# A change to a kernel

A Trainium2 kernel in raw Bass. Each change is traced through the code before it is run; then its result is given, and at the end why.

## The reference

~~~python
import numpy as np
import jax
import jax.numpy as jnp
def _softmax(x, axis=-1):
    return jax.nn.softmax(x, axis=axis)
def _gelu(x):
    return jax.nn.gelu(x, approximate=True)
def _silu(x):
    return jax.nn.silu(x)
def _sigmoid(x):
    return jax.nn.sigmoid(x)
def _layernorm(x, axis=-1, eps=1e-05):
    m = jnp.mean(x, axis=axis, keepdims=True)
    v = jnp.var(x, axis=axis, keepdims=True)
    return (x - m) / jnp.sqrt(v + eps)
def _scatter_add(tgt, idx, src, axis=0):
    return tgt.at[idx].add(src)
def _segment_sum(src, seg, n):
    return jax.ops.segment_sum(src, seg, n)
kernel_name = 'mk_adj_preln_d1_adj_r2_48ab88'
def setup_inputs(seed: int=0):
    np.random.seed(seed)
    _w = jnp.asarray
    def _rec_inputs():
        import jax
        import jax.numpy as jnp
        _gk = jax.random.key(seed)
        x = -0.0005207 + 1.001 * jax.random.normal(jax.random.fold_in(_gk, 1), (8192, 128), jnp.float32)
        _w = (1.0 + jnp.arange(8192, dtype=jnp.float32)) ** (-0.5)
        _w = _w / _w.mean()
        _pij = jnp.clip(0.00195312 * _w[:, None] * _w[None, :], 0.0, 1.0)
        _a = jax.random.uniform(jax.random.fold_in(_gk, 2), (8192, 8192)) < _pij
        adj = _a.astype(jnp.int32)
        return (x, adj)
    x, adj = _rec_inputs()
    def _L0_gnn_setup():
        import jax, jax.numpy as jnp
        import numpy as np
        ALPHA = 0.2
        NEG_INF = -9000000000000000.0
        key = jax.random.key(seed)
        k1, k2, k3, k4 = jax.random.split(key, 4)
        N, F_in, F_out = (4096, 128, 128)
        x = jax.random.normal(k1, (N, F_in), dtype=jnp.float32)
        adj = jax.random.randint(k2, (N, N), 0, 2, dtype=jnp.int32)
        W = jax.random.normal(k3, (F_in, F_out), dtype=jnp.float32) * (1.0 / np.sqrt(F_in))
        a = jax.random.normal(k4, (2 * F_out, 1), dtype=jnp.float32) * 0.05
        return {'x': x, 'adj': adj, 'W': W, 'a': a}
    _L0_gnn_all = _L0_gnn_setup()
    _L0_gnn_in = {k: v for k, v in _L0_gnn_all.items() if k in ('W', 'a')}
    del _L0_gnn_all
    return {'x': x, 'adj': adj, 'L0_gnn_W': _L0_gnn_in['W'], 'L0_gnn_a': _L0_gnn_in['a']}
def reference(x, adj, L0_gnn_W, L0_gnn_a):
    import jax
    import jax.numpy as jnp
    def _L0_gnn_ref(x, adj, W, a):
        import jax, jax.numpy as jnp
        import numpy as np
        ALPHA = 0.2
        NEG_INF = -9000000000000000.0
        h = x @ W
        F_out = h.shape[1]
        a1 = a[:F_out, 0]
        a2 = a[F_out:, 0]
        s1 = h @ a1
        s2 = h @ a2
        e = jax.nn.leaky_relu(s1[:, None] + s2[None, :], negative_slope=ALPHA)
        scores = jnp.where(adj > 0, e, NEG_INF)
        attention = jax.nn.softmax(scores, axis=1)
        h_prime = attention @ h
        return jax.nn.elu(h_prime)
    h = jnp.maximum(_layernorm(x, axis=-1), 0.0)
    x = x + _L0_gnn_ref(h, adj, L0_gnn_W, L0_gnn_a)
    return x
_drawn_inputs = setup_inputs
def setup_inputs(seed=0):
    import zlib
    import numpy as np
    out = dict(_drawn_inputs(seed))
    spreads = {}
    factors = {}
    for name, (base, spread) in spreads.items():
        noise = np.random.default_rng([zlib.crc32(name.encode()), seed]).standard_normal(out[name].shape)
        drawn = base * np.exp(spread * noise) if base else spread * noise
        out[name] = jnp.asarray(drawn.astype(out[name].dtype))
    for name, factor in factors.items():
        out[name] = (out[name] * factor).astype(out[name].dtype)
    return out
~~~

## The kernel

This version passes the check below. Parts that the changes do not touch are left out, as marked.

~~~python
import concourse.bass as bass
from concourse import mybir
from contextlib import ExitStack
dt = mybir.dt
ALU = mybir.AluOpType
ACT = mybir.ActivationFunctionType
AX = mybir.AxisListType
ALPHA = 0.2
EPS = 1e-5
TWO, SIGN = 0x40, 0x80
EDGE = TWO | SIGN
TWO4, SIGN4 = TWO * 0x01010101, SIGN * 0x01010101
FP16_TOP = 32768.0
def build(nc, x, adj, W, a, out):
    N, F = x.shape
    P = 128
    NB = N // P
    NQ = 4
    QC = N // NQ
    NH = 2
    CC = QC // NH
    NS = 4
    NT = CC // 128
    NK = 4
    NJ = NH * NT * NK
    NI = NB // 2
    CH = 2 * NH
    R = F + 1
    UW = 2 * R + 6
    CW = CC // 4
    G = NJ // NK
    XP = 4
    GP = G // XP
# ... lines 34 to 39 left out
    with ctx:
        def sb(name, shape, d):
            return ctx.enter_context(nc.sbuf_tensor(name, shape, d))
        def bank(name):
            return ctx.enter_context(nc.psum_tensor(name, [P, 512], f32))
        def sem(name):
            return ctx.enter_context(nc.semaphore(name))
# ... lines 47 to 52 left out
        s2row = sb("s2row", [P, QC], f32)
# ... lines 54 to 58 left out
        h_bound = sb("h_bound", [P, 1], f32)
        mean_h = sb("mean_h", [P, F], f32)
# ... lines 61 to 66 left out
        ident = sb("ident", [P, P], f32)
        w_sb = sb("w_sb", [P, F], f32)
# ... lines 69 to 73 left out
        small = sb("small", [P, 20], f32)
        hn_t_high = sb("hn_t_high", [P, G // 2, NK * P], f32)
        bexp = sb("bexp", [P, 2, NJ], f32)
        bscaled = sb("bscaled", [P, 2, NJ], f32)
# ... lines 78 to 95 left out
        UVR = len(uv32)
        fallback, y, ymin, yexp, positive, xres, result = [
            hn[:, i // 2, 2 * (i % 2):2 * (i % 2) + 2, :] for i in range(7)]
        early = uv_flat[:, low_start - N:low_start].bitcast(f32)
        sel = early[:, 0:NQ * P].rearrange("p (g q a) -> p g q a", g=NQ, q=NQ)
        ln = early[:, NQ * P:NQ * P + 8 * NB].rearrange("p (i b) -> p i b", b=NB)
        stats = early[:, NQ * P + 8 * NB:NQ * P + 14 * NB].rearrange("p (b i) -> p b i", i=6)
        s_turned = early[:, NQ * P + 14 * NB:NQ * P + (14 + 8 * XP) * NB].rearrange("p (j a) -> p j a", a=32)
        s1_turned, s2_turned = s_turned[:, :, 0], s_turned[:, :, 16]
        later = NQ * P + (14 + 8 * XP) * NB
        w_t, w_sq, colmean_rep, ones = [early[:, later + P * i:later + P * (i + 1)] for i in range(4)]
        sums = uv_more[:, :, :, :].rearrange("p w k f -> p (w k f)")[:, 0:2 * R]\
            .rearrange("p (i c) -> p i c", c=R)
        edge_words = [edge[:, h, :].bitcast(u32) for h in range(NH)]
        code_words = [code[:, h, :].bitcast(u32) for h in range(NH)]
        acc_plus = [bank(f"acc_plus{i}") for i in range(2)]
        acc_minus = [bank(f"acc_minus{i}") for i in range(2)]
# ... lines 113 to 116 left out
        mean_ps = acc_minus[1][:, 0:F]
        max_ps = acc_minus[1][:, F:2 * F]
        s1b_ps = acc_minus[1][:, 512 - NS * NB:512]
        HB = 4
# ... lines 121 to 126 left out
        ident_ready = sem("ident_ready")
        ones_ready = sem("ones_ready")
        weights_step = sem("weights_step")
# ... lines 130 to 144 left out
        s2row_mm = sem("s2row_mm")
        s2_copied = sem("s2_copied")
# ... lines 147 to 150 left out
        s2max_ready = sem("s2max_ready")
        bexp_ready = sem("bexp_ready")
        aexp_ready = sem("aexp_ready")
        mean_step = sem("mean_step")
        mean_mm = sem("mean_mm")
        max_mm = sem("max_mm")
        rstd_ready = sem("rstd_ready")
        s_turned_parts = sem("s_turned_parts")
        bscaled_ready = sem("bscaled_ready")
        den_high = sem("den_high")
        den_low = sem("den_low")
        h_mm = sem("h_mm")
        uv32_ready = sem("uv32_ready")
        high_ready = sem("high_ready")
        low_pool = sem("low_pool")
        low_dve = sem("low_dve")
        edge_dve = sem("edge_dve")
        signs_ready = sem("signs_ready")
        s1_fetched = sem("s1_fetched")
        code_ready = sem("code_ready")
        code_turned = sem("code_turned")
# ... lines 172 to 176 left out
        sums_ready = sem("sums_ready")
        finish_step = sem("finish_step")
        elu_exp = sem("elu_exp")
        xres_landed = sem("xres_landed")
        result_ready = sem("result_ready")
        result_stored = sem("result_stored")
        FINISH_STEPS, HALF_STEPS = 9, 8
        POOL_GROUPS = (1, 3, 5, 7, 9, 11, 13, 15)
        DVE_EVACS = (4, 8, 9, 10, 11, 12, 13, 14, 15)
        LOW_DVE = (0, 14, 15)
        block = ctx.enter_context(nc.Block())
        def parity(n, q):
            return q % 2 if isinstance(n, int) and n == 0 else q // NH
        def half(n, q):
            return q // 2 if isinstance(n, int) and n == 0 else q % NH
        def load_first(eng, q):
            for s in range(NS):
                for g in range(NQ):
                    eng.dma_start(raw_slot[q][32 * g:32 * g + 32, s, :],
                                  adj_view[g, q % 2, s // 2, s % 2, 0, :, :, CC * (q // 2):CC * (q // 2 + 1)])\
                        .then_inc(adj_landed[q], 16)
        def load_rows(eng, n, q, landed):
            for s in range(2):
                for g in (0, 2, 1, 3):
                    eng.dma_start(raw_rows[q][32 * g:32 * g + 32, s, :],
                                  adj_view[g, q // 2, q % 2, s, n, :, :, :]).then_inc(landed, 16)
        def load_xres(eng, n):
            for s in range(NS):
                eng.dma_start(xres[32 * s:32 * s + 32, :, :], x_tiles[n, s // 2, s % 2, :, :, :, :])\
                    .then_inc(xres_landed, 16)
        def store_result(eng, n):
            for s in range(NS):
                eng.dma_start(out_tiles[n, s // 2, s % 2, :, :, :, :], result[32 * s:32 * s + 32, :, :])\
                    .then_inc(result_stored, 16)
        def store_half(eng, par, parts):
            for s in parts:
                eng.dma_start(out_tiles[NI - 1, s // 2, s % 2, :, :, par, :], result[32 * s:32 * s + 32, par, :])\
                    .then_inc(result_stored, 16)
        def load_x(eng, i, quarters, landed):
            for g in quarters:
                eng.dma_start(x_sb[:, i, g, :, :], x_quarters[g, :, i, :, :])\
                    .then_inc(landed, 16)
        def by_set(gr):
            return hn_t_parts[gr // GP].rearrange("f t (k n) -> f k t n", k=NK)[:, gr % GP, :, :]\
                .rearrange("f t (g b) -> f t g b", g=NQ)
        def by_node(bank_):
            return bank_[:, :].rearrange("f (g t b) -> f t g b", g=NQ, t=NK)
        def by_quarter(row, parts):
            return row.rearrange("p (g t) -> p g t", g=NQ)[:, :, NK * XP * parts[0]:NK * XP * (parts[-1] + 1)]
        def pool_groups(gr):
            return len([g for g in POOL_GROUPS if g <= gr])
        def wait_normalised(eng, gr):
            eng.wait_ge(hn_act, gr + 1 - pool_groups(gr))
            if pool_groups(gr):
                eng.wait_ge(hn_pool, pool_groups(gr))
        def evacs_dve(gr):
            return len([g for g in DVE_EVACS if g <= gr])
        def wait_evacuated(eng, gr):
            if evacs_dve(gr):
                eng.wait_ge(evac_dve, evacs_dve(gr))
            if gr + 1 > evacs_dve(gr):
                eng.wait_ge(evac_act, gr + 1 - evacs_dve(gr))
        def lows_dve(gr):
            return len([g for g in LOW_DVE if g <= gr])
        def lows_pool(gr):
            return 2 * (gr + 1) - lows_dve(gr)
        def den_columns(h, column):
            sets = slice(NJ // NH * h, NJ // NH * (h + 1))
            return uv[:, sets, :].rearrange("p j (w c) -> p j w c", c=UW)[:, :, :, column]
        def den_values(h):
            return bexp[:, :, NJ // NH * h:NJ // NH * (h + 1)].rearrange("p w j -> p j w")
        def low_part(eng, gr, w):
            lo = uv[:, NK * gr:NK * gr + NK, UW * w + R:UW * w + R + F]
            hi = uv[:, NK * gr:NK * gr + NK, UW * w:UW * w + F]
            return eng.tensor_tensor(lo, uv32[gr % UVR][w], hi, ALU.subtract)
        @block.sync
        def _(sp):
            for g in range(NQ):
                load_x(sp, 0, (g,), x_started[g])
            sp.dma_start(w_sb[:, :], W).then_inc(w_landed, 16)
            for i in range(2):
                sp.dma_start(a_sb[:, i:i + 1], a[i * F:(i + 1) * F, :]).then_inc(w_landed, 16)
            for g in range(NQ):
                load_x(sp, 1, (g,), x_followed[g])
            for i in range(2, XP):
                load_x(sp, i, range(NQ), x_landed[i])
            for q in range(CH):
                load_first(sp, q)
            for q in range(CH):
                sp.wait_ge(edge_dve, q + 1)
                load_rows(sp, 1, q, adj_landed[q])
            sp.wait_ge(low_pool, lows_pool(G - 1))
            sp.wait_ge(low_dve, lows_dve(G - 1))
            load_xres(sp, 0)
            with sp.Fori(2, NI) as n:
                sp.wait_ge(result_ready, n - 1)
                store_result(sp, n - 2)
                load_xres(sp, n - 1)
            sp.wait_ge(result_ready, NI - 1)
            store_result(sp, NI - 2)
            load_xres(sp, NI - 1)
            sp.wait_ge(result_ready, NI)
            store_half(sp, 0, range(NS))
            sp.wait_ge(result_ready, NI + 1)
            store_half(sp, 1, (0, 1))
            sp.wait_ge(result_stored, 16 * NS * (NI + 1))
        @block.gpsimd
        def _(pool):
            pool.memset(ident[:, :], 0.0).then_inc(ident_ready, 1)
            pool.wait_ge(ident_ready, 1)
            pool.affine_select(out=ident[:, :], in_=ident[:, :], compare_op=ALU.not_equal, fill=1.0,
                               base=0, pattern=[[-1, P]], channel_multiplier=1).then_inc(ident_ready, 1)
            pool.wait_ge(ident_ready, 2)
            for g in range(NQ):
                for q in range(NQ):
                    pool.tensor_copy(sel[:, g, q, :].rearrange("p (e l) -> p e l", l=4),
                                     ident[:, 32 * g:32 * g + 32].rearrange("p (l e) -> p e l", l=4))\
                        .then_inc(ident_ready, 1)
            for gr in POOL_GROUPS:
                pool.wait_ge(rstd_ready, gr // GP + 1)
                if gr >= 4:
                    pool.wait_ge(turned, gr - 3)
                for g in range(NQ):
                    b = NQ * gr + g
                    ins = pool.tensor_scalar(hn[:, gr % 4, g, :], x_sb[:, gr // GP, g, gr % GP, :], ln[:, 7, b:b + 1],
                                             ln[:, 3, b:b + 1], ALU.mult, ALU.add)
                ins.then_inc(hn_pool, 1)
            def refill(n, q):
                pool.wait_ge(edge_dve, CH * n + q - CH + 1)
                load_rows(pool, n, q, adj_landed_pool[q])
            def den_lows(h):
                pool.wait_ge(den_high, h + 1)
                pool.tensor_tensor(den_columns(h, R + F), den_values(h), den_columns(h, F), ALU.subtract)\
                    .then_inc(den_low, 1)
            for gr in range(G):
                if gr % NT == 0:
                    den_lows(gr // NT)
                for w in range(1 if gr in LOW_DVE else 2):
                    pool.wait_ge(high_ready, 2 * gr + w + 1)
                    low_part(pool, gr, w).then_inc(low_pool, 1)
            with pool.Fori(2, NI) as n:
                for q in range(CH):
                    refill(n, q)
        @block.scalar
        def _(act):
            def signs(n, q, groups):
                c = CH * n + q
                h, slot = half(n, q), q % 2
                looped = not isinstance(n, int)
                if groups[0] == 0 and (looped or c >= 2):
                    act.wait_ge(code_turned, c - 1)
                    if looped and q % NH == 0:
                        act.wait_ge(s1_fetched, 2 * n - 3 + parity(n, q))
                for s in groups:
                    bias = s1_now[:, parity(n, q), s:s + 1] if looped else s1bias_at(n, q, s)
                    act.activation(code[:, slot, s * CC:(s + 1) * CC], s2row[:, h * CC:(h + 1) * CC],
                                   ACT.Sign, bias=bias).then_inc(signs_ready, 1)
            def fetch_s1(n, par):
                act.activation(s1_now[:, par:par + 1, :], s1bias[:, bass.ds(2 * n + par, 1), :], ACT.Copy)\
                    .then_inc(s1_fetched, 1)
            def chunk(n, q):
                signs(n, q, range(NS))
            def s1bias_at(n, q, s):
                b = 2 * n + parity(n, q)
                return s1bias[:, bass.ds(b, 1), s:s + 1].rearrange("p b s -> p (b s)")
            def scale_plus(pair, par):
                first = isinstance(pair, int) and pair == 0
                act.wait_ge(chunk_summed, CH * pair + (3 + par if first else NH * par + NH))
                act.wait_ge(pair_factors, pair + 1)
                act.activation(scaled_plus[:, par, :], acc_plus[par][:, 0:2 * R], ACT.Copy,
                               scale=a_now[:, par:par + 1]).then_inc(plus_scaled, 1)
            def fetch_factors(pair):
                act.activation(a_now[:, :], a_plus[:, bass.ds(2 * pair, 2)], ACT.Copy)\
                    .then_inc(pair_factors, 1)
            def elu_exponential(pair):
                act.wait_ge(finish_step, FINISH_STEPS * pair + 8)
                act.activation(yexp[:, :, :], ymin[:, :, :], ACT.Exp).then_inc(elu_exp, 1)
            def last_exponential(par):
                act.wait_ge(finish_step, FINISH_STEPS * (NI - 1) + HALF_STEPS * par + 7)
                act.activation(yexp[:, par, :], ymin[:, par, :], ACT.Exp).then_inc(elu_exp, 1)
            def root(i):
                part = slice(i * NB // XP, (i + 1) * NB // XP)
                act.wait_ge(var_ready, i + 1)
                act.activation(ln[:, 2, part], ln[:, 1, part], ACT.Sqrt).then_inc(root_ready, 1)
            def normalise(gr):
                act.wait_ge(rstd_ready, gr // GP + 1)
                if gr >= 4:
                    act.wait_ge(turned, gr - 3)
                for g in range(NQ):
                    b = NQ * gr + g
                    ins = act.activation(hn[:, gr % 4, g, :], x_sb[:, gr // GP, g, gr % GP, :], ACT.Identity,
                                         scale=ln[:, 7, b:b + 1], bias=ln[:, 3, b:b + 1])
                ins.then_inc(hn_act, 1)
            def evacuate(gr):
                act.wait_ge(turned, gr + 1)
                act.activation(by_set(gr), by_node(work[gr % 4]), ACT.Relu,
                               accum_out=colsum[:, gr:gr + 1]).then_inc(evac_act, 1)
            def s2_rows(i):
                act.wait_ge(s2row_mm, i + 1)
                act.activation(s2row[:, 512 * i:512 * (i + 1)].rearrange("p (m b k) -> p m b k", k=NK, b=32),
                               s2row_ps[:, :].rearrange("p (m k b) -> p m b k", k=NK, b=32),
                               ACT.Copy).then_inc(s2_copied, 1)
            def spread_wa():
                act.wait_ge(pe_weights, 3)
                act.activation(wa_rep[:, 0:32].rearrange("p (i o) -> p i o", i=2),
                               misc_ps[:, 128:130].rearrange("p (i o) -> p i o", o=1).to_broadcast([P, 2, 16]),
                               ACT.Copy).then_inc(wa_ready, 1)
                act.activation(wa_rep[:, 32:64], misc_ps[:, 129:130].to_broadcast([P, 32]), ACT.Copy)\
                    .then_inc(wa_ready, 1)
# ... lines 386 to 402 left out
            root(3)
            act.wait_ge(weights_step, 3)
            act.activation(small[:, 3:4], small[:, 2:3], ACT.Sqrt, scale=float(F)).then_inc(bound_root, 1)
            normalise(10)
            normalise(12)
            normalise(14)
            act.wait_ge(minus_one, 1)
            act.activation(small[:, 11:12], small[:, 7:8], ACT.Exp)
            s2_rows(1)
            act.wait_ge(s1bias_ready, 1)
            act.wait_ge(s2_copied, 2)
            signs(0, 0, (0, 1, 2, 3))
            def den_highs(h):
                act.wait_ge(bexp_ready, 3)
                act.activation(den_columns(h, F), den_values(h), ACT.Copy).then_inc(den_high, 1)
            def s1_columns():
                act.wait_ge(s1bias_ready, 2)
                for s in range(NS):
                    rows = slice(32 * s, 32 * s + 32)
                    ins = act.activation(s1col[rows, :], s1bias[rows, :, s], ACT.Copy)
                ins.then_inc(s1col_ready, 1)
            def row_factors():
                act.wait_ge(s1col_ready, 1)
                for i in range(2):
                    act.activation(zmax[:, i, :], s1col[:, :], ACT.Relu, scale=(2 * i - 1) * (1.0 - ALPHA),
                                   bias=small[:, 18 + i:19 + i]).then_inc(zmax_ready, 1)
                act.wait_ge(zmax_ready, 2)
                act.activation(a_plus[:, :], zmax[:, 0, :], ACT.Exp, scale=-1.0).then_inc(aexp_ready, 1)
                act.activation(a_minus[:, :], zmax[:, 1, :], ACT.Exp, scale=-1.0).then_inc(aexp_ready, 1)
            def high_parts(gr):
                for w in range(2):
                    act.wait_ge(uv32_ready, 2 * gr + w + 1)
                    act.activation(uv[:, NK * gr:NK * gr + NK, UW * w:UW * w + F],
                                   uv32[gr % UVR][w], ACT.Copy).then_inc(high_ready, 1)
            act.wait_ge(s_turned_parts, XP)
            act.wait_ge(s2_step, 2)
            act.activation(bexp[:, 0, :], s2_turned, ACT.Exp, bias=small[:, 16:17]).then_inc(bexp_ready, 1)
            act.activation(bexp[:, 1, :], s2_turned, ACT.Exp, bias=small[:, 17:18],
                           scale=ALPHA).then_inc(bexp_ready, 1)
            act.wait_ge(weights_step, 6)
            act.wait_ge(bexp_ready, 2)
            act.activation(bscaled[:, :, :], bexp[:, :, :], ACT.Copy, scale=small[:, 8:9]).then_inc(bscaled_ready, 1)
            act.wait_ge(bscaled_ready, 1)
            act.activation(bexp[:, :, :], bexp[:, :, :], ACT.Copy, scale=FP16_TOP).then_inc(bexp_ready, 1)
            den_highs(0)
            high_parts(0)
            s2_rows(2)
            signs(0, 1, (0,))
            high_parts(1)
            signs(0, 1, (1,))
            high_parts(2)
            s2_rows(3)
            signs(0, 1, (2, 3))
            high_parts(3)
            high_parts(4)
            signs(0, 2, (0,))
            high_parts(5)
            signs(0, 2, (1, 2))
            high_parts(6)
            signs(0, 2, (3,))
            high_parts(7)
            act.wait_ge(h_mm, G // 2)
# ... lines 465 to 492 left out
            def iteration(n):
                fetch_factors(n - 1)
                scale_plus(n - 1, 0)
                fetch_s1(n, 0)
                chunk(n, 0)
                chunk(n, 1)
                fetch_s1(n, 1)
                chunk(n, 2)
                scale_plus(n - 1, 1)
                chunk(n, 3)
                elu_exponential(n - 1)
# ... lines 504 to 506 left out
            fetch_factors(NI - 1)
            scale_plus(NI - 1, 0)
            last_exponential(0)
            scale_plus(NI - 1, 1)
            last_exponential(1)
            act.wait_ge(result_ready, NI + 1)
            store_half(act, 1, (2, 3))
        @block.vector
        def _(dve):
            dve.memset(ones[:, :], 1.0).then_inc(ones_ready, 1)
            dve.memset(small[:, 7:8], -1.0).then_inc(minus_one, 1)
            for i, factor in enumerate((-1.0, -ALPHA, ALPHA - 1.0, 1.0 - ALPHA)):
                dve.memset(small[:, 12 + i:13 + i], factor).then_inc(minus_one, 1)
            step = [0]
            taken = [0] * (XP + 1)
            def statistics(i, count):
                for k in range(taken[i], min(taken[i] + count, NQ * GP) if i < XP else 0):
                    g, m = k // GP, k % GP
                    if i < 2 and m == 0:
                        dve.wait_ge((x_started, x_followed)[i][g], 16)
                    elif i >= 2 and k == 0:
                        dve.wait_ge(x_landed[i], 16 * NQ)
                    dve.bn_stats(stats[:, NQ * (GP * i + m) + g, :], x_sb[:, i, g, m, :]).then_inc(stats_taken, 1)
                    taken[i] = k + 1
            def after(ins, ahead, count=1):
                step[0] += 1
                ins.then_inc(stats_step, 1)
                statistics(ahead, count)
                dve.wait_ge(stats_step, step[0])
            def variances(i):
# ... lines 537 to 548 left out
                dve.scalar_tensor_tensor(ln[:, 1, part], ln[:, 5, part], 1.0 / F, ln[:, 6, part],
                                         ALU.mult, ALU.add).then_inc(var_ready, 1)
                statistics(ahead, 3)
            def inverse_roots(i):
# ... lines 553 to 561 left out
                dve.scalar_tensor_tensor(ln[:, 3, part], ln[:, 0, part], -0.5, ln[:, 7, part],
                                         ALU.mult, ALU.mult).then_inc(rstd_ready, 1)
            def evacuate(groups):
                for gr in groups:
                    dve.wait_ge(turned, gr + 1)
                    dve.tensor_scalar(by_set(gr), by_node(work[gr % 4]), 0.0, None, ALU.max, ALU.add,
                                      accum_out=colsum[:, gr:gr + 1]).then_inc(evac_dve, 1)
            def weights():
                dve.wait_ge(w_landed, 48)
                dve.tensor_tensor(w_sq, w_sb[:, :], w_sb[:, :], ALU.mult).then_inc(weights_step, 1)
                dve.wait_ge(pe_weights, 1)
                dve.tensor_copy(w_t, misc_ps[:, 0:F]).then_inc(weights_step, 1)
            def weights_largest():
                dve.wait_ge(pe_weights, 3)
                dve.wait_ge(wa_ready, 2)
                dve.reduce_max(small[:, 2:3], misc_ps[:, 256:256 + F], AX.X).then_inc(weights_step, 1)
            def bound():
                dve.wait_ge(bound_root, 1)
                dve.tensor_scalar(h_bound[:, :], small[:, 3:4], 1e-30, None, ALU.max).then_inc(weights_step, 1)
                dve.wait_ge(weights_step, 4)
                dve.reciprocal(small[:, 6:7], h_bound[:, :]).then_inc(weights_step, 1)
                dve.wait_ge(weights_step, 5)
                dve.tensor_scalar(small[:, 8:9], small[:, 6:7], FP16_TOP, None, ALU.mult).then_inc(weights_step, 1)
            def s1_copy(parts):
                dve.wait_ge(s1_spread_mm, 2 if parts[0] else 1)
                dve.tensor_copy(by_quarter(s1bias[:, :, :].rearrange("p b s -> p (b s)"), parts),
                                by_quarter(s1b_ps, parts)).then_inc(s1bias_ready, 1)
            def s2_largest():
                dve.wait_ge(s_turned_parts, XP)
                dve.reduce_max(small[:, 0:1], s2_turned, AX.X).then_inc(s2_step, 1)
            def s2_shifts():
                dve.wait_ge(max_mm, 1)
                dve.reduce_max(small[:, 1:2], max_ps, AX.X).then_inc(s2max_ready, 1)
                dve.wait_ge(s2max_ready, 1)
                dve.wait_ge(minus_one, 5)
                dve.tensor_scalar(small[:, 16:20], small[:, 12:16], small[:, 1:2], None, ALU.mult).then_inc(s2_step, 1)
            def s_turn(i):
                dve.wait_ge(s_mm, i + 1)
                dve.transpose(s_turned[:, 16 * i:16 * (i + 1), :],
                              s_ps[i % 2][:, :].rearrange("p (j b) -> p j b", b=32))\
                    .then_inc(s_turned_parts, 1)
            def first_edges(q, parts=1, part=0):
                dve.wait_ge(adj_landed[q], 256)
                if q >= 2:
                    dve.wait_ge(code_ready, q - 1)
                columns = slice(NS * CC // parts * part, NS * CC // parts * (part + 1))
                ins = dve.tensor_scalar(edge[:, q % 2, columns],
                                        raw_slot[q].rearrange("p s c -> p (s c)")[:, columns],
                                        0.0, float(EDGE), ALU.is_gt, ALU.mult)
                if part == parts - 1:
                    ins.then_inc(edge_dve, 1)
            def edges(n, par, slots=(0, 1)):
                for s2 in slots:
                    q = 2 * par + s2
                    if isinstance(n, int) and n == 1:
                        dve.wait_ge(adj_landed[q], 384)
                    else:
                        dve.wait_ge(adj_landed_pool[q], 128 * n - 128)
                    if s2 == 0:
                        dve.wait_ge(code_ready, CH * n + 2 * par)
                    dve.tensor_scalar(edge[:, :, 2 * s2 * CC:(2 * s2 + 2) * CC].rearrange("p h (s c) -> p s h c", c=CC),
                                      raw_rows[q].rearrange("p s (h c) -> p s h c", c=CC),
                                      0.0, float(EDGE), ALU.is_gt, ALU.mult).then_inc(edge_dve, 1)
            def codes(n, q):
                c = CH * n + q
                slot = q % 2
                dve.wait_ge(edge_dve, c + 1 if isinstance(n, int) and n == 0 else CH * n + q // 2 * 2 + 2)
                dve.wait_ge(signs_ready, NS * c + NS)
                dve.scalar_tensor_tensor(code_words[slot], code_words[slot], TWO4, edge_words[slot],
                                         ALU.bitwise_xor, ALU.bitwise_and).then_inc(code_ready, 1)
            def masks(n, q, first=False):
                c = CH * n + q
                slot = q % 2
                dve.wait_ge(code_ready, c + 1)
                if not first:
                    dve.wait_ge(chunk_summed, c - 1)
                dve.transpose(plus[:, slot, :].rearrange("p (t s a) -> p s t a", s=NS, a=32),
                              code_words[slot].rearrange("p (s t b) -> p s t b", s=NS, b=32))\
                    .then_inc(code_turned, 1)
                dve.wait_ge(code_turned, c + 1)
                dve.tensor_scalar(minus[:, slot, :], plus[:, slot, :], SIGN4, 1,
                                  ALU.bitwise_and, ALU.logical_shift_right).then_inc(masks_ready, 1)
            def chunk(n, q):
                codes(n, q)
                masks(n, q)
            def add_minus(b, par):
                dve.wait_ge(plus_scaled, b + 1)
                dve.scalar_tensor_tensor(both[:, par, :], acc_minus[par][:, 0:2 * R], a_minus[:, bass.ds(b, 1)],
                                         scaled_plus[:, par, :], ALU.mult, ALU.add).then_inc(both_added, 1)
                dve.wait_ge(both_added, b + 1)
                dve.tensor_tensor(sums[:, par, :], both[:, par, 0:R], both[:, par, R:2 * R],
                                  ALU.add).then_inc(sums_ready, 1)
# ... lines 654 to 686 left out
            def finish_last(par):
# ... lines 688 to 705 left out
                dve.wait_ge(finish_step, base + 6)
                dve.tensor_scalar(ymin[:, par, :], y[:, par, :], 0.0, None, ALU.min).then_inc(finish_step, 1)
                if par == 0:
                    dve.wait_ge(xres_landed, 16 * NS * NI)
                    dve.wait_ge(result_stored, 16 * NS * (NI - 1))
                dve.scalar_tensor_tensor(positive[:, par, :], y[:, par, :], 0.0, xres[:, par, :],
                                         ALU.max, ALU.add).then_inc(finish_step, 1)
                dve.wait_ge(finish_step, base + 8)
                dve.wait_ge(elu_exp, NI + par)
                dve.scalar_tensor_tensor(result[:, par, :], yexp[:, par, :], -1.0, positive[:, par, :],
                                         ALU.add, ALU.add).then_inc(result_ready, 1)
            def column_means():
                wait_evacuated(dve, G - 1)
                dve.reduce_sum(colmean[:, :], colsum[:, :], AX.X).then_inc(mean_step, 1)
                dve.wait_ge(mean_step, 1)
                dve.tensor_scalar(colmean_rep, ones[:, :], colmean[:, :], 1.0 / N,
                                  ALU.mult, ALU.mult).then_inc(mean_step, 1)
            variances(0)
            inverse_roots(0)
# ... lines 725 to 735 left out
            evacuate((9,))
            first_edges(0, 2, 0)
            evacuate((10,))
            evacuate((11,))
            s_turn(1)
            evacuate((12,))
            evacuate((13,))
            bound()
            s1_copy((0,))
            evacuate((14,))
            evacuate((15,))
            first_edges(0, 2, 1)
            s_turn(2)
            s_turn(3)
            s2_largest()
            column_means()
            s2_shifts()
            def scaled_factors(gr):
                dve.wait_ge(h_mm, gr + 1)
                if gr >= UVR:
                    dve.wait_ge(low_pool, lows_pool(gr - UVR))
                    dve.wait_ge(low_dve, lows_dve(gr - UVR))
                h4 = work[gr % HB][:, :].rearrange("p (k f) -> p k f", k=NK)
                for w in range(2):
                    factor = bscaled[:, w, NK * gr:NK * gr + NK].rearrange("p (k o) -> p k o", o=1)\
                        .to_broadcast([P, NK, F])
                    dve.tensor_tensor(uv32[gr % UVR][w], h4, factor, ALU.mult).then_inc(uv32_ready, 1)
            def low(gr):
                dve.wait_ge(high_ready, 2 * gr + 2)
                low_part(dve, gr, 1).then_inc(low_dve, 1)
            dve.wait_ge(bscaled_ready, 1)
            scaled_factors(0)
            codes(0, 0)
            masks(0, 0, first=True)
            s1_copy((1, 2, 3))
            low(0)
            scaled_factors(1)
            scaled_factors(2)
            first_edges(1)
            scaled_factors(3)
            dve.wait_ge(mean_mm, 1)
            dve.tensor_copy(mean_h[:, :], mean_ps).then_inc(mean_step, 1)
            codes(0, 1)
            scaled_factors(4)
            masks(0, 1, first=True)
            scaled_factors(5)
            scaled_factors(6)
            first_edges(2)
            scaled_factors(7)
            scaled_factors(8)
            codes(0, 2)
            scaled_factors(9)
            masks(0, 2)
            first_edges(3)
            scaled_factors(10)
            scaled_factors(11)
            scaled_factors(12)
            codes(0, 3)
            scaled_factors(13)
            masks(0, 3)
            scaled_factors(14)
            scaled_factors(15)
            low(14)
            edges(1, 0, (0,))
# ... lines 800 to 826 left out
        def _(pe):
            pe.wait_ge(w_landed, 48)
            pe.wait_ge(ident_ready, 2)
            pe.transpose(misc_ps[:, 0:F], w_sb[:, :], ident[:, :]).then_inc(pe_weights, 1)
            pe.wait_ge(weights_step, 2)
            pe.matmul(misc_ps[:, 256:256 + F], ones[:, :], w_sq, start=True, stop=True)\
                .then_inc(pe_weights, 1)
            pe.matmul(misc_ps[:, 128:130], w_t, a_sb[:, :], start=True, stop=True).then_inc(pe_weights, 1)
            def sets_of(i):
                part = hn_t_low if i < 2 else hn_t_high[:, :, :]
                sets = part.rearrange("f m (k g b) -> f g (m k) b", k=NK, g=NQ)
                return sets[:, :, NK * GP * (i % 2):NK * GP * (i % 2 + 1), :]
            def s_along(i):
                wait_evacuated(pe, GP * i + GP - 1)
                pe.wait_ge(wa_ready, 2)
                if i >= 2:
                    pe.wait_ge(s_turned_parts, i - 1)
                for g in range(NQ):
                    ins = pe.matmul(s_ps[i % 2][32 * g:32 * g + 32, :], wa_rep[:, 0:32], sets_of(i)[:, g, :, :],
                                    start=True, stop=True)
                ins.then_inc(s_mm, 1)
            def s2row_along(i):
                if i:
                    pe.wait_ge(s2_copied, i)
                for g in range(NQ):
                    ins = pe.matmul(s2row_ps[32 * g:32 * g + 32, :], wa_rep[:, 32:64], sets_of(i)[:, g, :, :],
                                    start=True, stop=True)
                ins.then_inc(s2row_mm, 1)
            def s1_spread(parts):
                pe.wait_ge(s_turned_parts, parts[-1] + 1)
                if parts[0]:
                    pe.wait_ge(s2max_ready, 1)
                pe.wait_ge(ident_ready, 2 + NQ * NQ)
                turned_parts = s1_turned[:, 4 * NS * parts[0]:4 * NS * (parts[-1] + 1)]
                for g in range(NQ):
                    ins = pe.matmul(by_quarter(s1b_ps, parts)[:, g, :], sel[:, g, :, :].rearrange("p q a -> p (q a)"),
                                    turned_parts.rearrange("p (t s r) -> p t r s", s=NS, r=2), start=True, stop=True)
                ins.then_inc(s1_spread_mm, 1)
            def largest_spread():
                pe.wait_ge(s2_step, 1)
                pe.wait_ge(s1bias_ready, 1)
                pe.matmul(max_ps, small[:, 0:1].to_broadcast([P, P]), ident[:, :], start=True, stop=True)\
                    .then_inc(max_mm, 1)
            def h_group(gr):
                if gr >= HB:
                    pe.wait_ge(uv32_ready, 2 * (gr - HB) + 2)
                for k in range(NK):
                    ins = pe.matmul(work[gr % HB][:, P * k:P * (k + 1)], hn_t[gr][:, P * k:P * (k + 1)],
                                    w_sb[:, :], start=True, stop=True)
                ins.then_inc(h_mm, 1)
            for gr in range(G):
# ... lines 878 to 890 left out
                if gr == 13:
                    pe.wait_ge(weights_step, 3)
                    s1_spread((0,))
            s_along(2)
            s_along(3)
            h_group(0)
            largest_spread()
            h_group(1)
            s2row_along(2)
            s1_spread((1, 2, 3))
            h_group(2)
            h_group(3)
            plus8 = [plus[:, i, :].bitcast(dt.float8e4).rearrange("p (t i k) -> p t k i", t=NT, k=NK)
                     for i in range(2)]
            minus8 = [minus[:, i, :].bitcast(dt.float8e4).rearrange("p (t i k) -> p t k i", t=NT, k=NK)
                      for i in range(2)]
            def products(par, slot, gr):
                for k in range(NK):
                    j = NK * gr + k
                    ends = dict(start=(j == 0), stop=(j == NJ - 1))
                    pe.matmul(acc_plus[par][:, 0:2 * R], plus8[slot][:, gr % NT, k, :], uv[:, j, 0:2 * R], **ends)
                    ins = pe.matmul(acc_minus[par][:, 0:2 * R], minus8[slot][:, gr % NT, k, :],
                                    uv[:, j, UW:UW + 2 * R], **ends)
                return ins
            def chunk(n, q):
                pe.wait_ge(masks_ready, CH * n + q + 1)
                pe.ldweights(uv[:, 0, 0:P], tile_position=(0, 0))
                for t in range(NT):
                    ins = products(q // NH, q % 2, NT * (q % NH) + t)
                ins.then_inc(chunk_summed, 1)
            BEHIND = 4
            def first_products(par, gr):
                pe.wait_ge(low_pool, lows_pool(gr))
                pe.wait_ge(low_dve, lows_dve(gr))
                if gr % NT == 0:
                    pe.wait_ge(den_low, gr // NT + 1)
                    pe.wait_ge(masks_ready, 2 * (gr // NT) + par + 1)
                ins = products(par, par, gr)
                if gr % NT == NT - 1:
                    ins.then_inc(chunk_summed, 1)
            def first_half(gr):
                h_group(gr + HB)
                first_products(0, gr)
            first_half(0)
            pe.wait_ge(mean_step, 2)
            pe.wait_ge(s1bias_ready, 2)
            pe.matmul(mean_ps, colmean_rep, w_sb[:, :], start=True, stop=True).then_inc(mean_mm, 1)
            first_half(1)
            s2row_along(3)
            for gr in range(2, BEHIND):
                first_half(gr)
            pe.wait_ge(mean_step, 3)
            pe.wait_ge(s2_copied, XP)
            for gr in range(BEHIND, NT):
                first_half(gr)
# ... lines 946 to 954 left out
            with pe.Fori(1, NI) as n:
                for q in range(CH):
                    if q % NH == 0:
                        pe.wait_ge(both_added, 2 * n + q // NH - 1)
                    chunk(n, q)
_INS = ['x', 'adj', 'L0_gnn_W', 'L0_gnn_a']
def kernel(**inputs):
# ... lines 962 to 966 left out
    for name in _INS:
        arr = _np.ascontiguousarray(inputs[name])
        arrays[f"in_{name}_dram"] = arr
        args.append(nc.dram_tensor(f"in_{name}_dram", arr.shape, mybir.dt.from_np(arr.dtype),
                                   kind="ExternalInput").ap())
    args.append(nc.dram_tensor("out_dram", tuple(inputs['x'].shape), dt.float32, kind="ExternalOutput").ap())
# ... lines 973 to 976 left out
~~~

## The check

Each version is built for the chip and then run in the instruction-level simulator with its race detector on. The run must end, and the outputs must be finite and agree with the reference within bounds. A version can fail by a data race, a semaphore race, a deadlock, NaN or inf, wrong values, a read of memory that it has not written, or a refusal by the build. The simulator fills memory that was never written with NaN and refuses most reads of bytes that still belong to an earlier tile.

## Change 1, to the kernel above

~~~diff
--- before.py
+++ after.py
@@ -103,7 +103,7 @@
         s_turned = early[:, NQ * P + 14 * NB:NQ * P + (14 + 8 * XP) * NB].rearrange("p (j a) -> p j a", a=32)
         s1_turned, s2_turned = s_turned[:, :, 0], s_turned[:, :, 16]
         later = NQ * P + (14 + 8 * XP) * NB
-        w_t, w_sq, colmean_rep, ones = [early[:, later + P * i:later + P * (i + 1)] for i in range(4)]
+        w_t, w_sq, colmean_rep, ones, minus_ident = [early[:, later + P * i:later + P * (i + 1)] for i in range(5)]
         sums = uv_more[:, :, :, :].rearrange("p w k f -> p (w k f)")[:, 0:2 * R]\
             .rearrange("p (i c) -> p i c", c=R)
         edge_words = [edge[:, h, :].bitcast(u32) for h in range(NH)]
@@ -156,7 +156,8 @@
         max_mm = sem("max_mm")
         rstd_ready = sem("rstd_ready")
         s_turned_parts = sem("s_turned_parts")
-        bscaled_ready = sem("bscaled_ready")
+        w_bounded = sem("w_bounded")
+        den_scaled = sem("den_scaled")
         den_high = sem("den_high")
         den_low = sem("den_low")
         h_mm = sem("h_mm")
@@ -180,10 +181,11 @@
         xres_landed = sem("xres_landed")
         result_ready = sem("result_ready")
         result_stored = sem("result_stored")
+        result_stored_pool = sem("result_stored_pool")
         FINISH_STEPS, HALF_STEPS = 9, 8
         POOL_GROUPS = (1, 3, 5, 7, 9, 11, 13, 15)
         DVE_EVACS = (4, 8, 9, 10, 11, 12, 13, 14, 15)
-        LOW_DVE = (0, 14, 15)
+        LOW_DVE = (0, 1, 2, 8, 11, 14, 15)
         block = ctx.enter_context(nc.Block())
         def parity(n, q):
             return q % 2 if isinstance(n, int) and n == 0 else q // NH
@@ -208,10 +210,10 @@
             for s in range(NS):
                 eng.dma_start(out_tiles[n, s // 2, s % 2, :, :, :, :], result[32 * s:32 * s + 32, :, :])\
                     .then_inc(result_stored, 16)
-        def store_half(eng, par, parts):
+        def store_half(eng, par, parts, stored):
             for s in parts:
                 eng.dma_start(out_tiles[NI - 1, s // 2, s % 2, :, :, par, :], result[32 * s:32 * s + 32, par, :])\
-                    .then_inc(result_stored, 16)
+                    .then_inc(stored, 16)
         def load_x(eng, i, quarters, landed):
             for g in quarters:
                 eng.dma_start(x_sb[:, i, g, :, :], x_quarters[g, :, i, :, :])\
@@ -244,7 +246,7 @@
             sets = slice(NJ // NH * h, NJ // NH * (h + 1))
             return uv[:, sets, :].rearrange("p j (w c) -> p j w c", c=UW)[:, :, :, column]
         def den_values(h):
-            return bexp[:, :, NJ // NH * h:NJ // NH * (h + 1)].rearrange("p w j -> p j w")
+            return bscaled[:, :, NJ // NH * h:NJ // NH * (h + 1)].rearrange("p w j -> p j w")
         def low_part(eng, gr, w):
             lo = uv[:, NK * gr:NK * gr + NK, UW * w + R:UW * w + R + F]
             hi = uv[:, NK * gr:NK * gr + NK, UW * w:UW * w + F]
@@ -276,10 +278,11 @@
             store_result(sp, NI - 2)
             load_xres(sp, NI - 1)
             sp.wait_ge(result_ready, NI)
-            store_half(sp, 0, range(NS))
+            store_half(sp, 0, range(NS), result_stored)
             sp.wait_ge(result_ready, NI + 1)
-            store_half(sp, 1, (0, 1))
-            sp.wait_ge(result_stored, 16 * NS * (NI + 1))
+            store_half(sp, 1, (0, 1), result_stored)
+            sp.wait_ge(result_stored, 16 * NS * (NI + 1) - 16)
+            sp.wait_ge(result_stored_pool, 16)
         @block.gpsimd
         def _(pool):
             pool.memset(ident[:, :], 0.0).then_inc(ident_ready, 1)
@@ -292,6 +295,7 @@
                     pool.tensor_copy(sel[:, g, q, :].rearrange("p (e l) -> p e l", l=4),
                                      ident[:, 32 * g:32 * g + 32].rearrange("p (l e) -> p e l", l=4))\
                         .then_inc(ident_ready, 1)
+            pool.tensor_scalar(minus_ident, ident[:, :], -1.0, None, ALU.mult).then_inc(ident_ready, 1)
             for gr in POOL_GROUPS:
                 pool.wait_ge(rstd_ready, gr // GP + 1)
                 if gr >= 4:
@@ -301,6 +305,8 @@
                     ins = pool.tensor_scalar(hn[:, gr % 4, g, :], x_sb[:, gr // GP, g, gr % GP, :], ln[:, 7, b:b + 1],
                                              ln[:, 3, b:b + 1], ALU.mult, ALU.add)
                 ins.then_inc(hn_pool, 1)
+            pool.wait_ge(weights_step, 6)
+            pool.tensor_scalar(w_sb[:, :], w_sb[:, :], small[:, 8:9], None, ALU.mult).then_inc(w_bounded, 1)
             def refill(n, q):
                 pool.wait_ge(edge_dve, CH * n + q - CH + 1)
                 load_rows(pool, n, q, adj_landed_pool[q])
@@ -317,6 +323,8 @@
             with pool.Fori(2, NI) as n:
                 for q in range(CH):
                     refill(n, q)
+            pool.wait_ge(result_ready, NI + 1)
+            store_half(pool, 1, (3,), result_stored_pool)
         @block.scalar
         def _(act):
             def signs(n, q, groups):
@@ -413,7 +421,7 @@
             act.wait_ge(s2_copied, 2)
             signs(0, 0, (0, 1, 2, 3))
             def den_highs(h):
-                act.wait_ge(bexp_ready, 3)
+                act.wait_ge(den_scaled, 1)
                 act.activation(den_columns(h, F), den_values(h), ACT.Copy).then_inc(den_high, 1)
             def s1_columns():
                 act.wait_ge(s1bias_ready, 2)
@@ -435,15 +443,13 @@
                     act.activation(uv[:, NK * gr:NK * gr + NK, UW * w:UW * w + F],
                                    uv32[gr % UVR][w], ACT.Copy).then_inc(high_ready, 1)
             act.wait_ge(s_turned_parts, XP)
+            act.wait_ge(s2max_ready, 1)
+            act.activation(bexp[:, 0, :], s2_turned, ACT.Exp, bias=small[:, 1:2]).then_inc(bexp_ready, 1)
             act.wait_ge(s2_step, 2)
-            act.activation(bexp[:, 0, :], s2_turned, ACT.Exp, bias=small[:, 16:17]).then_inc(bexp_ready, 1)
             act.activation(bexp[:, 1, :], s2_turned, ACT.Exp, bias=small[:, 17:18],
                            scale=ALPHA).then_inc(bexp_ready, 1)
-            act.wait_ge(weights_step, 6)
             act.wait_ge(bexp_ready, 2)
-            act.activation(bscaled[:, :, :], bexp[:, :, :], ACT.Copy, scale=small[:, 8:9]).then_inc(bscaled_ready, 1)
-            act.wait_ge(bscaled_ready, 1)
-            act.activation(bexp[:, :, :], bexp[:, :, :], ACT.Copy, scale=FP16_TOP).then_inc(bexp_ready, 1)
+            act.activation(bscaled[:, :, :], bexp[:, :, :], ACT.Copy, scale=FP16_TOP).then_inc(den_scaled, 1)
             den_highs(0)
             high_parts(0)
             s2_rows(2)
@@ -451,8 +457,8 @@
             high_parts(1)
             signs(0, 1, (1,))
             high_parts(2)
+            signs(0, 1, (2, 3))
             s2_rows(3)
-            signs(0, 1, (2, 3))
             high_parts(3)
             high_parts(4)
             signs(0, 2, (0,))
@@ -510,12 +516,12 @@
             scale_plus(NI - 1, 1)
             last_exponential(1)
             act.wait_ge(result_ready, NI + 1)
-            store_half(act, 1, (2, 3))
+            store_half(act, 1, (2,), result_stored)
         @block.vector
         def _(dve):
             dve.memset(ones[:, :], 1.0).then_inc(ones_ready, 1)
             dve.memset(small[:, 7:8], -1.0).then_inc(minus_one, 1)
-            for i, factor in enumerate((-1.0, -ALPHA, ALPHA - 1.0, 1.0 - ALPHA)):
+            for i, factor in enumerate((1.0, ALPHA, 1.0 - ALPHA, ALPHA - 1.0)):
                 dve.memset(small[:, 12 + i:13 + i], factor).then_inc(minus_one, 1)
             step = [0]
             taken = [0] * (XP + 1)
@@ -591,7 +597,7 @@
                 dve.reduce_max(small[:, 0:1], s2_turned, AX.X).then_inc(s2_step, 1)
             def s2_shifts():
                 dve.wait_ge(max_mm, 1)
-                dve.reduce_max(small[:, 1:2], max_ps, AX.X).then_inc(s2max_ready, 1)
+                dve.tensor_reduce(small[:, 1:2], max_ps, AX.X, ALU.min).then_inc(s2max_ready, 1)
                 dve.wait_ge(s2max_ready, 1)
                 dve.wait_ge(minus_one, 5)
                 dve.tensor_scalar(small[:, 16:20], small[:, 12:16], small[:, 1:2], None, ALU.mult).then_inc(s2_step, 1)
@@ -739,17 +745,17 @@
             evacuate((11,))
             s_turn(1)
             evacuate((12,))
-            evacuate((13,))
             bound()
             s1_copy((0,))
+            evacuate((13,))
             evacuate((14,))
             evacuate((15,))
-            first_edges(0, 2, 1)
             s_turn(2)
             s_turn(3)
             s2_largest()
             column_means()
             s2_shifts()
+            first_edges(0, 2, 1)
             def scaled_factors(gr):
                 dve.wait_ge(h_mm, gr + 1)
                 if gr >= UVR:
@@ -757,24 +763,27 @@
                     dve.wait_ge(low_dve, lows_dve(gr - UVR))
                 h4 = work[gr % HB][:, :].rearrange("p (k f) -> p k f", k=NK)
                 for w in range(2):
-                    factor = bscaled[:, w, NK * gr:NK * gr + NK].rearrange("p (k o) -> p k o", o=1)\
+                    factor = bexp[:, w, NK * gr:NK * gr + NK].rearrange("p (k o) -> p k o", o=1)\
                         .to_broadcast([P, NK, F])
                     dve.tensor_tensor(uv32[gr % UVR][w], h4, factor, ALU.mult).then_inc(uv32_ready, 1)
             def low(gr):
                 dve.wait_ge(high_ready, 2 * gr + 2)
                 low_part(dve, gr, 1).then_inc(low_dve, 1)
-            dve.wait_ge(bscaled_ready, 1)
+            dve.wait_ge(w_bounded, 1)
+            dve.wait_ge(bexp_ready, 2)
             scaled_factors(0)
             codes(0, 0)
+            scaled_factors(1)
             masks(0, 0, first=True)
+            low(0)
             s1_copy((1, 2, 3))
-            low(0)
-            scaled_factors(1)
             scaled_factors(2)
+            low(1)
             first_edges(1)
             scaled_factors(3)
+            low(2)
             dve.wait_ge(mean_mm, 1)
-            dve.tensor_copy(mean_h[:, :], mean_ps).then_inc(mean_step, 1)
+            dve.tensor_scalar(mean_h[:, :], mean_ps, h_bound[:, :], 1.0 / FP16_TOP, ALU.mult, ALU.mult).then_inc(mean_step, 1)
             codes(0, 1)
             scaled_factors(4)
             masks(0, 1, first=True)
@@ -785,11 +794,13 @@
             scaled_factors(8)
             codes(0, 2)
             scaled_factors(9)
+            low(8)
             masks(0, 2)
             first_edges(3)
             scaled_factors(10)
             scaled_factors(11)
             scaled_factors(12)
+            low(11)
             codes(0, 3)
             scaled_factors(13)
             masks(0, 3)
@@ -865,9 +876,12 @@
             def largest_spread():
                 pe.wait_ge(s2_step, 1)
                 pe.wait_ge(s1bias_ready, 1)
-                pe.matmul(max_ps, small[:, 0:1].to_broadcast([P, P]), ident[:, :], start=True, stop=True)\
+                pe.wait_ge(ident_ready, 3 + NQ * NQ)
+                pe.matmul(max_ps, small[:, 0:1].to_broadcast([P, P]), minus_ident, start=True, stop=True)\
                     .then_inc(max_mm, 1)
             def h_group(gr):
+                if gr == 0:
+                    pe.wait_ge(w_bounded, 1)
                 if gr >= HB:
                     pe.wait_ge(uv32_ready, 2 * (gr - HB) + 2)
                 for k in range(NK):
@@ -900,6 +914,7 @@
             s1_spread((1, 2, 3))
             h_group(2)
             h_group(3)
+            s2row_along(3)
             plus8 = [plus[:, i, :].bitcast(dt.float8e4).rearrange("p (t i k) -> p t k i", t=NT, k=NK)
                      for i in range(2)]
             minus8 = [minus[:, i, :].bitcast(dt.float8e4).rearrange("p (t i k) -> p t k i", t=NT, k=NK)
@@ -933,10 +948,10 @@
                 first_products(0, gr)
             first_half(0)
             pe.wait_ge(mean_step, 2)
+            pe.wait_ge(w_bounded, 1)
             pe.wait_ge(s1bias_ready, 2)
             pe.matmul(mean_ps, colmean_rep, w_sb[:, :], start=True, stop=True).then_inc(mean_mm, 1)
             first_half(1)
-            s2row_along(3)
             for gr in range(2, BEHIND):
                 first_half(gr)
             pe.wait_ge(mean_step, 3)
~~~

### Trace

1. The diff, hunk by hunk.
- `minus_ident` becomes a fifth 128-column f32 view in `early`.
- Semaphore `bscaled_ready` is replaced by `w_bounded` and `den_scaled`; `result_stored_pool` is added. `LOW_DVE` grows to (0,1,2,8,11,14,15).
- `store_half` takes its semaphore, and SP's last waits change. `den_values` reads `bscaled`.
- Pool writes `minus_ident`, scales `w_sb` in place and stores one part of the last half.
- ACT: `den_highs` waits on `den_scaled`; the exponentials use `small[:,1:2]` and `small[:,17:18]`; `bscaled` becomes bexp*FP16_TOP; `signs(0,1,(2,3))` moves ahead of `s2_rows(3)`; ACT stores part 2 only.
- DVE: factor signs flip and the max becomes a min; `evacuate((13,))` and `first_edges(0,2,1)` move; factors come from `bexp`; there are more `low` calls; `mean_h` is rescaled.
- PE: `largest_spread` uses `minus_ident`; `w_bounded` waits are added; `s2row_along(3)` moves before `first_half(0)`.

2. Constants: N=8192, NB=64, QC=2048, CC=1024, NT=8, NJ=64, G=16, GP=4. `early` has N two-byte elements, so 4096 f32 if `uv_flat` is 16-bit. `later` = 512+896+2048 = 3456, and 3456+5*128 = 4096, an exact fit. Does a uv write hit `minus_ident` before its read? `low_start` is left out. `largest_spread` precedes `h_group(1)` on PE, whose matmuls complete in order, and the later high parts come after `act.wait_ge(h_mm, G // 2)`. The first eight groups would touch `early` only if `low_start` were small, and the old views there would suffer too. `mean_ps`, the last `early` reader on PE, precedes `h_group(5)`, so h_mm 8 covers it.

3. `ident_ready`: 2 + 16 copies + 1 = 19, and PE waits for 3+16 = 19. Pool reads `ident` after its own wait for 2. The output and input are SBUF f32, legal on Pool. `max_ps[m,n]` = -small[n], so its min is -smax. Factors (1, α, 1-α, α-1) times -smax give -smax, -α·smax, -(1-α)smax and (1-α)smax, the old four values. `small[:,1:2]` equals the old `small[:,16:17]`, and `act.wait_ge(s2max_ready, 1)` covers it.

4. Does anything still need unscaled `w_sb`? Its readers are the PE transpose (pe_weights 1) and `w_sq` (weights_step 1). `w_t` waits pe_weights 1 and gives weights_step 2; Pool waits for 6, so both are behind it. `wa` comes from `w_t`, unscaled. `small[:,8:9]` is equal on all partitions, since ones.T @ w_sq gives every row the same sums. `h4*bexp` equals the old `h*bexp*small8`. `mean_h` is multiplied by h_bound/FP16_TOP, undoing the scale. `h_group(0)` and the mean matmul both wait `w_bounded`. Closed.

5. Can the moved `bound`/`s1_copy((0,))` deadlock before `evacuate((13,))`? `s1_spread((0,))` runs in the PE loop at gr=13. The four-slot `work` rotation makes transposes of group 13 need evacuation 9, group 15 evacuation 11. `s1_copy((0,))` therefore does not need evacuation 13. Pool's wait on weights_step 6 comes after its groups, so it does not hold up group 13 or 15. Some PE lines in the loop are left out; the printed ones make no cycle.

6. `low` calls: low(0) waits high_ready 2, low(1) 4, low(2) 6, low(8) 18, low(11) 24. Each follows its own `scaled_factors`. low(2) needs ACT through `high_parts(2)`, behind `s2_rows(2)`, which needs s2row_mm 3, issued by PE earlier. low(8) needs h_mm 9 and `high_parts(8)`; `signs(0,3)` would need only code_turned 2, from `masks(0,1)`. `lows_pool(2)` = 6-3 = 3 and `lows_dve(2)` = 3 match the issued counts. ACT's order around groups 8 to 11 is left out; no printed cycle.

7. `s2row_along(3)` waits s2_copied 3, so ACT must pass `high_parts(0)`: uv32_ready 2 from `scaled_factors(0)`, which needs h_mm 1, w_bounded and bexp_ready 2. All come from before that PE point. Moving it ahead of all products also cannot newly overwrite an accumulator.

8. Stores: `result_stored` receives 4(NI-1)+4+2+1 = 4NI+3 increments of 16, and SP waits 16*4(NI+1)-16, the same number. Pool's one store gives 16 on its own semaphore. Closed.

9. The ACT reorder. `signs(0,1,...)` reads h = 1//2 = 0, columns 0:1024, written by `s2_rows(0)` and `(1)` and guarded by `act.wait_ge(s2_copied, 2)`. `signs(0,2,...)` reads h = 1, columns 1024:2048, of which `s2_rows(3)` writes 1536:2048. What orders that write before the read? `signs` for c=2 waits only code_turned 1, from `masks(0,0)`. No ACT wait for s2_copied 4 is printed between them.

10. Before the change: `s2_rows(3)` preceded `signs(0,1,(2,3))`; these raised signs_ready to 8; DVE `codes(0,1)` waited for 8; `scaled_factors(4)` followed it and raised uv32_ready to 9 and 10; `high_parts(4)` waited for those, ahead of `signs(0,2,(0,))`. That chain closed the write.

11. After the change, signs_ready 8 is raised before `s2_rows(3)`. The later ACT signals are s2_copied 4 and high_ready 7 onward. Can one reach uv32_ready 10? `scaled_factors(4)` waits h_mm 5 (`h_group(4)`, needing uv32_ready 2) and lows of group 4-UVR. DVE has passed only high_ready 6 in `low(2)`. Group 3's low would matter only with UVR = 1; the length of `uv32` is left out, but a ring indexed by `gr % UVR` suggests more than one. PE waits s2_copied 4 only before `first_half(4)`, too late.

12. So four high-part activations separate write and read on ACT, but no semaphore orders them. The Trainium skill's Vector engine page reports a stale same-engine read-after-write on ScalarE too (an accumulator output used as the next scale) and says one intervening DVE op removes the effect. On silicon this distance may therefore be harmless. A detector that orders accesses by semaphores would still report it; the kernel otherwise waits on its own engine's results, as `act.wait_ge(bexp_ready, 2)` shows.

13. `s2_rows(2)` stays closed: s2_copied 3 leads to `s2row_along(3)`, then s2row_mm 4, then ACT's wait. `bscaled` is closed by `act.wait_ge(den_scaled, 1)`, and Pool's read of it by den_high. The moved `first_edges(0,2,1)` still precedes `codes(0,0)`, which waits edge_dve 1.

14. Weighing: arithmetic, counts, space and waits close on the printed lines. What stays open is the read of `s2row` columns 1536:2048 in `signs(0,2,(0,))` after `s2_rows(3)` on the same queue. It holds on every schedule as a missing ordering, though the values would probably be right. The forecast is a data race, with real doubt about how strictly a same-engine pair this far apart is judged.

Verdict before the run: it fails with a data race (chance of passing: 47 in 100).

### Result

The version failed with a data race.

~~~text
RaceCondition: Single-core race (core 0)
READ(s2row) without proper synchronization with prior op WRITE(s2row) which is Activation instruction #69, but this READ is only synchronized with Activation instructions through #68.
Prior Instruction I-671 : ACT Activation wait:S[s2row_mm]>=4 out=[dt.float32@s2row_set+1536:[[2048, 128], [1, 512]]] in=[dt.float32@acc_plus1_set:[[512, 128], [128, 4], [1, 32], [32, 4]], 0, 1, 0] func=ActivationFunctionType.Copy  update:S[s2_copied]++1
Current Instruction I-681 : ACT Activation wait:S[code_turned]>=1 out=[dt.int8@code_set:[[8192, 128], [1, 1024]]] in=[dt.float32@s2row_set+1024:[[2048, 128], [1, 1024]], dt.float32@s1bias_set:[[256, 128], [1, 1]], 1, 0] func=ActivationFunctionType.Sign  update:S[signs_ready]++1
~~~

## Trying a fix

Step 9 found it: I-671 is `s2_rows(3)`, writing `s2row` from 1536, and I-681 is `signs(0, 2, (0,))`, reading from 1024 but synchronized only through #68, before write #69. The repair tried here supplies a wait for the fourth `s2_copied`, keeping the new order.

~~~diff
--- before.py
+++ after.py
@@ -462,4 +462,5 @@
             high_parts(3)
             high_parts(4)
+            act.wait_ge(s2_copied, XP)
             signs(0, 2, (0,))
             high_parts(5)
~~~

`XP` is 4, and only the four `s2_rows` calls raise `s2_copied`, so the wait covers both writes of columns 1024:2048. The fourth increment comes from an earlier ACT instruction, so the wait cannot deadlock, and later chunks follow it on the queue. No count or space changes. The remaining risk is a second fault behind the first, perhaps where `minus_ident` lies in `early` or around the left-out lines; the printed waits elsewhere close. Chance of passing: 88 in 100.

The patched version passed the check.

The run confirms that the added wait cures the fault: the reported race is gone and no second one showed, though the patched version was not run on a chip. The wait orders the read after its own producer and leaves the moved signs in place. The forecast's "only the four `s2_rows` calls" leans on left-out lines, since the call `s2_rows(0)` is not printed.

## Why change 1 failed

The rule comes from the message: a read on ACT of what ACT wrote earlier needs a semaphore path from the write or an explicit drain after it, and queue order alone does not count. In the passing kernel the round trip over DVE through `codes(0, 1)` and `scaled_factors(4)` gave that path, because the signs that started it came after `s2_rows(3)`.

On a chip, harm is unclear: the Trainium skill's Vector engine page reports stale same-engine reads with nothing between, a ScalarE accumulator output used as the next `scale` included, and says one intervening DVE op removes them. Here four ACT activations from `high_parts(3)` and `high_parts(4)` lie between.

The trace in hindsight. The verdict was right. Steps 9 to 11 decided it and hold: they name the pair of accesses, the lost path, and the wait on `code_turned` that is too early to help.



Steps 2, 5, 6 and 11 leaned on left-out lines (`low_start`, the PE and ACT middles, the length of `uv32`). The patched version keeps everything else of the change and passes, which settles those doubts for the simulator only.

To carry over. When a write is moved past instructions on its own engine that raised a semaphore, check whether its later same-engine reader was ordered only through that semaphore's round trip over another engine, and recount which increment now follows the write.
